# A change to a kernel

A Trainium2 kernel in raw Bass. Each change is traced through the code before it is run; then its result is given, and at the end why.

## The inputs

From the reference program:

~~~python
kernel_name = 'mk_adj_preln_d1_adj_r2_330335'
_drawn_inputs = setup_inputs
def setup_inputs(seed: int=0):
    np.random.seed(seed)
    _w = jnp.asarray
    def _rec_inputs():
        import jax
        import jax.numpy as jnp
        _gk = jax.random.key(seed)
        x = -0.003407 + 1.001 * jax.random.normal(jax.random.fold_in(_gk, 1), (64, 128, 128), jnp.float32)
        _a = jax.random.bernoulli(jax.random.fold_in(_gk, 2), 0.015625, (64, 128, 128))
        _a = jnp.logical_or(_a, jnp.swapaxes(_a, -1, -2))
        _a = jnp.logical_or(_a, jnp.eye(128, dtype=bool))
        _af = _a.astype(jnp.float32)
        _af = _af * jax.random.uniform(jax.random.fold_in(_gk, 3), (64, 128, 128), jnp.float32, 0.05, 1)
        adj = _af
        return (x, adj)
    x, adj = _rec_inputs()
    def _L0_gnn_setup():
        import jax, jax.numpy as jnp
        import numpy as np
        B, S, H, HID = (1, 512, 128, 128)
        LN_EPS = 1e-05
        def _layernorm(y, gamma, beta):
            mu = jnp.mean(y, axis=-1, keepdims=True)
            var = jnp.mean(jnp.square(y - mu), axis=-1, keepdims=True)
            return (y - mu) * jax.lax.rsqrt(var + LN_EPS) * gamma + beta
        key = jax.random.key(seed)
        ks = jax.random.split(key, 8)
        x = jax.random.normal(ks[0], (B, S, H), dtype=jnp.float32)
        adj = jax.random.uniform(ks[1], (B, S, S), dtype=jnp.float32)
        W1 = jax.random.normal(ks[2], (2 * H, HID), dtype=jnp.float32) / np.sqrt(2 * H)
        b1 = jnp.zeros((HID,), dtype=jnp.float32)
        W2 = jax.random.normal(ks[3], (HID, HID), dtype=jnp.float32) / np.sqrt(HID)
        b2 = jnp.zeros((HID,), dtype=jnp.float32)
        gamma = jnp.ones((HID,), dtype=jnp.float32)
        beta = jnp.zeros((HID,), dtype=jnp.float32)
        return {'x': x, 'adj': adj, 'W1': W1, 'b1': b1, 'W2': W2, 'b2': b2, 'gamma': gamma, 'beta': beta}
    _L0_gnn_all = _L0_gnn_setup()
    _L0_gnn_in = {k: v for k, v in _L0_gnn_all.items() if k in ('W1', 'b1', 'W2', 'b2', 'gamma', 'beta')}
    del _L0_gnn_all
    return {'x': x, 'adj': adj, 'L0_gnn_W1': _L0_gnn_in['W1'], 'L0_gnn_b1': _L0_gnn_in['b1'], 'L0_gnn_W2': _L0_gnn_in['W2'], 'L0_gnn_b2': _L0_gnn_in['b2'], 'L0_gnn_gamma': _L0_gnn_in['gamma'], 'L0_gnn_beta': _L0_gnn_in['beta']}
def setup_inputs(seed=0):
    import zlib
    import numpy as np
    out = dict(_drawn_inputs(seed))
    spreads = {'L0_gnn_b1': (0.0, 0.1),
     'L0_gnn_b2': (0.0, 0.1),
     'L0_gnn_gamma': (1.0, 0.2),
     'L0_gnn_beta': (0.0, 0.1)}
    factors = {}
    for name, (base, spread) in spreads.items():
        noise = np.random.default_rng([zlib.crc32(name.encode()), seed]).standard_normal(out[name].shape)
        drawn = base * np.exp(spread * noise) if base else spread * noise
        out[name] = jnp.asarray(drawn.astype(out[name].dtype))
    for name, factor in factors.items():
        out[name] = (out[name] * factor).astype(out[name].dtype)
    return out
~~~

## The kernel

This version passes the check below.

~~~python
import concourse.bass as bass
from concourse import mybir
from contextlib import ExitStack
def gnn_layer(nc, x, adj, w1, b1, w2, b2, gamma, beta, out):
    F32, F32R, F16, BF16, I32 = (mybir.dt.float32, mybir.dt.float32r, mybir.dt.float16,
                                 mybir.dt.bfloat16, mybir.dt.int32)
    ALU, ACT, AX = mybir.AluOpType, mybir.ActivationFunctionType, mybir.AxisListType
    BATCHES, NODES, FEAT = x.shape
    P = 128
    CHUNKS = 6
    EDGES = CHUNKS * P
    HALF = EDGES // 2
    WINDOWS = -(-NODES * NODES // EDGES)
    GB = 4
    GROUPS = BATCHES // GB
    BODY = 2 * GB
    HEAD = 2 * GB
    LOOPED = BATCHES - HEAD - BODY
    EPS = 1e-05
    assert NODES == P and FEAT == P and LOOPED % BODY == 0
    x_d = x.rearrange("b n f -> n b f")
    adj_d = adj.rearrange("b n m -> n b m")
    out_d = out.rearrange("b n f -> n b f")
    ctx = ExitStack()
    with ctx:
        def sb(name, shape, dt=F32):
            return ctx.enter_context(nc.sbuf_tensor(name, shape, dt))
        def pb(name, shape, dt=F32):
            return ctx.enter_context(nc.psum_tensor(name, shape, dt))
        def sem(name):
            return ctx.enter_context(nc.semaphore(name))
        ident = sb("ident", [P, P])
        before = sb("before", [P, P], BF16)
        upto = sb("upto", [P, P], BF16)
        minus_half = sb("minus_half", [P, CHUNKS])
        eps_x = sb("eps_x", [P, GB])
        eps_z = sb("eps_z", [P, CHUNKS])
        tri = sb("tri", [P, P])
        ones = sb("ones", [P, P], BF16)
        ones_f = sb("ones_f", [P, P])
        position_f = sb("position_f", [P, EDGES])
        position = sb("position", [P, EDGES], F16)
        number = sb("number", [P, EDGES], F16)
        number_col = sb("number_col", [P, CHUNKS])
        restart = sb("restart", [P, GB * P], BF16)
        w1_sb = sb("w1_sb", [P, 2 * P])
        b1_col = sb("b1_col", [P, 1])
        w2_in = sb("w2_in", [P, P])
        w2_c = sb("w2_c", [P, P])
        b2_all = sb("b2_all", [P, P])
        b2_c = sb("b2_c", [P, P])
        b2_part = sb("b2_part", [P, 3, P], BF16)
        b2_rest = sb("b2_rest", [P, 2, P])
        b2_rows = sb("b2_rows", [P, 3, P], BF16)
        b2_k = sb("b2_k", [P, P], BF16)
        mean_w = sb("mean_w", [P, 2])
        gamma_all = sb("gamma_all", [P, P])
        gamma_s = sb("gamma_s", [P, P])
        beta_all = sb("beta_all", [P, P])
        window = sb("window", [P, 1])
        most = sb("most", [P, GB])
        most_1 = sb("most_1", [P, 1])
        most_i = sb("most_i", [P, 1], I32)
        x_g = [sb(f"x_g{i}", [P, GB, P]) for i in range(2)]
        adj_g = [sb(f"adj_g{i}", [P, GB, P]) for i in range(2)]
        res_g = [sb(f"res_g{i}", [P, GB, P]) for i in range(2)]
        out_g = [sb(f"out_g{i}", [P, GB, P]) for i in range(2)]
        edge_g = [sb(f"edge_g{i}", [P, GB * P], BF16) for i in range(2)]
        rank_g = [sb(f"rank_g{i}", [P, GB * P]) for i in range(2)]
        count_g = sb("count_g", [P, GB], BF16)
        bound_g = [sb(f"bound_g{i}", [P, 2 * GB]) for i in range(2)]
        stats_g = sb("stats_g", [P, GB, 6])
        mv_g = [sb(f"mv_g{i}", [P, GB, 2]) for i in range(2)]
        rstd_g = [sb(f"rstd_g{i}", [P, GB]) for i in range(2)]
        degree_g = [sb(f"degree_g{i}", [P, GB]) for i in range(2)]
        r = sb("r", [P, P])
        rT = sb("rT", [P, P])
        numbers = [sb(f"numbers{i}", [P, P], F32R) for i in range(2)]
        past = sb("past", [P, EDGES], F16)
        src_hot = [sb(f"src_hot{i}", [P, EDGES], F32R) for i in range(2)]
        dst_hot = sb("dst_hot", [P, EDGES], F32R)
        proj_hi = [sb(f"proj_hi{i}", [P, 2 * P], F32R) for i in range(2)]
        proj_lo = [sb(f"proj_lo{i}", [P, 2 * P], F32R) for i in range(2)]
        table = [sb(f"table{i}", [P, 4 * P], F32R) for i in range(2)]
        hidden = sb("hidden", [P, EDGES])
        z_sb = [sb(f"z_sb{i}", [P, EDGES]) for i in range(2)]
        square = sb("square", [P, EDGES])
        sumsq = sb("sumsq", [P, CHUNKS])
        rstd = sb("rstd", [P, CHUNKS])
        own = sb("own", [P, EDGES], BF16)
        weight = [sb(f"weight{i}", [P, EDGES]) for i in range(4)]
        scaled = [sb(f"scaled{i}", [P, P]) for i in range(2)]
        xvar = sb("xvar", [P, GB])
        var = sb("var", [P, CHUNKS])
        beta_x = sb("beta_x", [P, P])
        bankA = pb("bankA", [P, 2, 512])
        bankZ = pb("bankZ", [P, 2, 512])
        bankW = pb("bankW", [P, CHUNKS, 2 * P])
        bankH = pb("bankH", [P, 512])
        edges_ps = bankA[:, :, 0:HALF]
        z_ps = bankZ[:, :, 0:HALF]
        out_ps = bankH[:, 0:P]
        bound_ps = bankH[:, 2 * P:2 * P + 2 * GB]
        xT_ps = bankH[:, 0:P]
        proj_ps = bankH[:, 0:2 * P]
        adjT_ps = bankH[:, 2 * P:3 * P]
        numT_ps = bankH[:, 3 * P:4 * P]
        def halves(t):
            return t.rearrange("p (a n) -> p a n", a=2)
        def chunk(t, k):
            return t[:, k * P:(k + 1) * P]
        def z_chunk(k):
            return bankZ[:, k // 3, (k % 3) * P:(k % 3 + 1) * P]
        r_done = sem("r_done")
        xT_done = sem("xT_done")
        rT_done = sem("rT_done")
        hi_done = sem("hi_done")
        lo_done = sem("lo_done")
        numbers_done = sem("numbers_done")
        past_done = sem("past_done")
        src_done = sem("src_done")
        tableT_done = sem("tableT_done")
        table_done = sem("table_done")
        adj_lo_done = sem("adj_lo_done")
        found_done = sem("found_done")
        dst_done = sem("dst_done")
        pre_done = sem("pre_done")
        hidden_done = sem("hidden_done")
        z_done = sem("z_done")
        sumsq_done = sem("sumsq_done")
        z_sb_done = sem("z_sb_done")
        var_done = sem("var_done")
        rstd_done = sem("rstd_done")
        rows_done = sem("rows_done")
        own_done = sem("own_done")
        weight_done = sem("weight_done")
        sum_done = sem("sum_done")
        scaled_done = sem("scaled_done")
        beta_done = sem("beta_done")
        base_done = sem("base_done")
        out_done = sem("out_done")
        edge_done = sem("edge_done")
        rank_done = sem("rank_done")
        count_done = sem("count_done")
        boundmm_done = sem("boundmm_done")
        bound_done = sem("bound_done")
        stats_done = sem("stats_done")
        mean_done = sem("mean_done")
        xvar_done = sem("xvar_done")
        xrstd_done = sem("xrstd_done")
        degree_done = sem("degree_done")
        x_in = [sem(f"x_in{i}") for i in range(2)]
        adj_in = [sem(f"adj_in{i}") for i in range(2)]
        res_in = [sem(f"res_in{i}") for i in range(2)]
        stored = [sem(f"stored{i}") for i in range(2)]
        params_in = sem("params_in")
        pool_set = sem("pool_set")
        const_set = sem("const_set")
        window_set = sem("window_set")
        flag_step = sem("flag_step")
        flag_set = sem("flag_set")
        block = ctx.enter_context(nc.Block())
        def reach(eng, s, value):
            if not isinstance(value, int) or value > 0:
                eng.wait_ge(s, value)
        def sweep(eng, step, done):
            for c in range(-3, HEAD):
                step(0, done, c, lambda b: 0 <= b < BATCHES)
            with eng.Fori(0, LOOPED - BODY + 1, BODY) as m:
                for c in range(HEAD, HEAD + BODY):
                    step(m, m + done, c, lambda b: True)
            for c in range(HEAD + LOOPED, BATCHES + GB):
                step(0, done, c, lambda b: 0 <= b < BATCHES)
        def sweeps(eng, make):
            sweep(eng, make(True), 0)
            if make.__name__ == "vector_steps":
                make.flag()
            eng.wait_ge(flag_set, 1)
            edges = eng.value_load(most_i[P - 1:P, 0:1], min_val=0, max_val=NODES * NODES)
            with eng.If(edges > EDGES):
                with eng.Fori(BATCHES, BATCHES * WINDOWS, BATCHES) as done:
                    if make.__name__ == "vector_steps":
                        make.advance(done)
                    sweep(eng, make(False), done)
        def groups_of(v, g):
            return (v // GB if isinstance(v, int) else v * 1 // GB) + g + 1
        def loads_of(v, g):
            return v * (16 // (2 * GB)) + 16 * (g // 2 + 1)
        @block.sync
        def _(sp):
            sp.dma_start(x_g[0][:, :, :], x_d[:, 0:GB, :]).then_inc(x_in[0], 16)
            sp.dma_start(adj_g[0][:, :, :], adj_d[:, 0:GB, :]).then_inc(adj_in[0], 16)
            for dst, src in ((w1_sb[:, 0:P], w1[0:P, :]), (w1_sb[:, P:2 * P], w1[P:2 * P, :]),
                             (b1_col[:, :], b1.rearrange("(k a) -> k a", a=1)), (w2_in[:, :], w2),
                             (b2_all[:, :], b2.partition_broadcast(P)),
                             (gamma_all[:, :], gamma.partition_broadcast(P)),
                             (beta_all[:, :], beta.partition_broadcast(P))):
                sp.dma_start(dst, src).then_inc(params_in, 16)
            def held(value):
                return value if isinstance(value, int) else sp.snap(value)
            def sync_steps(first):
                def step(m, v, c, live):
                    if c % GB == 3 and live(c - 4):
                        g = (c - 4) // GB
                        at = bass.ds(held(m + GB * g), GB)
                        sp.wait_ge(out_done, v + c - 4 + 1)
                        sp.dma_start(out_d[:, at, :], out_g[g % 2][:, :, :]).then_inc(stored[g % 2], 16)
                    g = c // GB + 1
                    if (c % GB == 0 or c == -3 and not first) and live(GB * g):
                        i = g % 2
                        at = bass.ds(held(m + GB * g), GB)
                        used = held(v + GB * (g - 1))
                        if not first:
                            used_out = held(v + GB * (g - 2) + GB)
                            last_store = held(loads_of(v, g) - 16 * GROUPS // 2)
                        if first:
                            reach(sp, base_done, used)
                        reach(sp, r_done, used)
                        reach(sp, tableT_done, used)
                        sp.dma_start(x_g[i][:, :, :], x_d[:, at, :]).then_inc(x_in[i], 16)
                        sp.dma_start(adj_g[i][:, :, :], adj_d[:, at, :]).then_inc(adj_in[i], 16)
                        if not first:
                            sp.wait_ge(stored[i], last_store)
                            sp.wait_ge(out_done, used_out)
                            sp.dma_start(res_g[i][:, :, :], out_d[:, at, :]).then_inc(res_in[i], 16)
                return step
            def all_stored(windows):
                for i in range(2):
                    sp.wait_ge(stored[i], 16 * (GROUPS // 2) * windows)
            sweep(sp, sync_steps(True), 0)
            all_stored(1)
            sp.wait_ge(flag_set, 1)
            edges = sp.value_load(most_i[P - 1:P, 0:1], min_val=0, max_val=NODES * NODES)
            with sp.If(edges > EDGES):
                with sp.Fori(BATCHES, BATCHES * WINDOWS, BATCHES) as done:
                    sweep(sp, sync_steps(False), done)
                all_stored(WINDOWS)
        @block.gpsimd
        def _(pool):
            pool.iota(position_f[:, :], [[1, EDGES]], base=0, channel_multiplier=0,
                      allow_small_or_imprecise_dtypes=True).then_inc(pool_set, 1)
            pool.iota(number_col[:, :], [[P, CHUNKS]], base=1, channel_multiplier=1,
                      allow_small_or_imprecise_dtypes=True).then_inc(pool_set, 1)
            pool.memset(ones_f[:, :], 1.0).then_inc(pool_set, 1)
            pool.memset(minus_half[:, :], -0.5).then_inc(pool_set, 1)
            pool.memset(eps_x[:, :], EPS).then_inc(pool_set, 1)
            pool.memset(eps_z[:, :], EPS * FEAT).then_inc(pool_set, 1)
            pool.wait_ge(pool_set, 6)
            for dst, op, base in ((ident, ALU.is_equal, 0), (tri, ALU.is_gt, 0)):
                pool.affine_select(out=dst[:, :], in_=ones_f[:, :], compare_op=op, fill=0.0, base=base,
                                   pattern=[[1, P]], channel_multiplier=-1).then_inc(pool_set, 1)
            def pool_steps(first):
                def step(m, v, c, live):
                    b = c
                    if live(b) and first:
                        g, k = b // GB, b % GB
                        pool.wait_ge(degree_done, (m // GB) + g + 1)
                        pool.wait_ge(x_in[g % 2], loads_of(v, g))
                        reach(pool, stored[g % 2], loads_of(v, g - 2))
                        reach(pool, base_done, v + b)
                        pool.tensor_tensor(beta_x[:, :], beta_all[:, :],
                                           degree_g[g % 2][:, k:k + 1].to_broadcast([P, P]),
                                           ALU.mult).then_inc(beta_done, 1)
                        pool.wait_ge(beta_done, v + b + 1)
                        pool.tensor_tensor(out_g[g % 2][:, k, :], x_g[g % 2][:, k, :], beta_x[:, :],
                                           ALU.add).then_inc(base_done, 1)
                    if live(c - 1):
                        b = c - 1
                        pool.wait_ge(sumsq_done, v + b + 1)
                        reach(pool, z_sb_done, v + b)
                        pool.tensor_tensor(var[:, :], sumsq[:, :], eps_z[:, :],
                                           ALU.add).then_inc(var_done, 1)
                        pool.wait_ge(var_done, v + b + 1)
                        pool.tensor_tensor(rstd[:, :], var[:, :], minus_half[:, :],
                                           ALU.pow).then_inc(rstd_done, 1)
                    b = c - 3
                    if live(b):
                        g, k = b // GB, b % GB
                        if first:
                            base = out_g[g % 2]
                            pool.wait_ge(base_done, v + b + 1)
                        else:
                            base = res_g[g % 2]
                            pool.wait_ge(res_in[g % 2], loads_of(v, g) - 16 * GROUPS // 2)
                            pool.wait_ge(stored[g % 2], loads_of(v, g - 2))
                        pool.wait_ge(scaled_done, v + b + 1)
                        pool.tensor_tensor(out_g[g % 2][:, k, :], base[:, k, :], scaled[b % 2][:, :],
                                           ALU.add).then_inc(out_done, 1)
                    if c % GB == 2 and live(c + 2):
                        g = (c + 2) // GB
                        pool.wait_ge(mean_done, groups_of(v, g))
                        reach(pool, xrstd_done, groups_of(v, g - 1))
                        pool.tensor_tensor(xvar[:, :], mv_g[g % 2][:, :, 1], eps_x[:, :],
                                           ALU.add).then_inc(xvar_done, 1)
                        pool.wait_ge(xvar_done, groups_of(v, g))
                        pool.tensor_tensor(rstd_g[g % 2][:, :], xvar[:, :], minus_half[:, 0:GB],
                                           ALU.pow).then_inc(xrstd_done, 1)
                return step
            sweeps(pool, pool_steps)
        @block.scalar
        def _(act):
            act.wait_ge(const_set, 1)
            def scalar_steps(first):
                def step(m, v, c, live):
                    if live(c + 1):
                        b = c + 1
                        act.wait_ge(xT_done, v + b + 1)
                        act.activation(rT[:, :], xT_ps, ACT.Copy).then_inc(rT_done, 1)
                    if live(c - 1):
                        b = c - 1
                        act.wait_ge(z_done, v + b + 1)
                        reach(act, rstd_done, v + b)
                        for k in range(CHUNKS):
                            last = act.activation(chunk(square, k), z_chunk(k), ACT.Square,
                                                  accum_out=sumsq[:, k:k + 1])
                        last.then_inc(sumsq_done, 1)
                    if live(c + 1):
                        b = c + 1
                        g, k = b // GB, b % GB
                        act.wait_ge(tableT_done, v + b + 1)
                        act.wait_ge(xrstd_done, groups_of(v, g))
                        act.activation(proj_hi[b % 2][:, :], proj_ps, ACT.Copy,
                                       scale=rstd_g[g % 2][:, k:k + 1]).then_inc(hi_done, 1)
                        act.activation(table[b % 2][:, 0:2 * P], bankH[:, 2 * P:4 * P], ACT.Copy)\
                           .then_inc(table_done, 1)
                    if live(c):
                        b = c
                        act.wait_ge(pre_done, v + b + 1)
                        act.activation(halves(hidden[:, :]), edges_ps, ACT.Relu, bias=b1_col[:, 0:1])\
                           .then_inc(hidden_done, 1)
                    if live(c - 1):
                        b = c - 1
                        act.wait_ge(rstd_done, v + b + 1)
                        reach(act, sum_done, v + b - 1)
                        for k in range(CHUNKS):
                            last = act.activation(chunk(z_sb[b % 2], k), z_chunk(k), ACT.Copy,
                                                  scale=rstd[:, k:k + 1])
                        last.then_inc(z_sb_done, 1)
                return step
            sweeps(act, scalar_steps)
        @block.vector
        def _(dve):
            made = [0]
            def then(ins):
                made[0] += 1
                ins.then_inc(window_set, 1)
                dve.wait_ge(window_set, made[0])
            then(dve.memset(restart[:, :], 1.0))
            dve.memset(ones[:, :], 1.0)
            dve.memset(window[:, :], 0.0)
            dve.memset(most[:, :], 0.0)
            for t in table:
                dve.memset(t[:, 3 * P:4 * P].bitcast(F32), 0.0)
            then(dve.memset(restart[:, :].rearrange("p (b n) -> p b n", b=GB)[:, :, 0:1], 0.0))
            dve.wait_ge(pool_set, 8)
            dve.tensor_copy(position[:, :], position_f[:, :])
            dve.tensor_scalar(number[:, :], position_f[:, :], 1.0, None, ALU.add)
            dve.tensor_copy(before[:, :], tri[:, :])
            then(dve.tensor_tensor(upto[:, :], tri[:, :], ident[:, :], ALU.add))
            dve.wait_ge(params_in, 16 * 7)
            dve.tensor_reduce(mean_w[:, 0:1], w2_in[:, :], AX.X, ALU.add)
            then(dve.tensor_reduce(mean_w[:, 1:2], b2_all[:, :], AX.X, ALU.add))
            then(dve.tensor_scalar(mean_w[:, :], mean_w[:, :], 1.0 / FEAT, None, ALU.mult))
            dve.tensor_scalar(w2_c[:, :], w2_in[:, :], mean_w[:, 0:1], None, ALU.subtract)
            then(dve.tensor_scalar(b2_c[:, :], b2_all[:, :], mean_w[:, 1:2], None, ALU.subtract))
            then(dve.tensor_copy(b2_part[:, 0, :], b2_c[:, :]))
            then(dve.tensor_tensor(b2_rest[:, 0, :], b2_c[:, :], b2_part[:, 0, :], ALU.subtract))
            then(dve.tensor_copy(b2_part[:, 1, :], b2_rest[:, 0, :]))
            then(dve.tensor_tensor(b2_rest[:, 1, :], b2_rest[:, 0, :], b2_part[:, 1, :], ALU.subtract))
            then(dve.tensor_copy(b2_part[:, 2, :], b2_rest[:, 1, :]))
            for n in range(3):
                last = dve.tensor_scalar(b2_rows[:, n, :], b2_part[:, n, :], ident[:, n:n + 1], None, ALU.mult)
            then(last)
            then(dve.tensor_tensor(b2_rows[:, 0, :], b2_rows[:, 0, :], b2_rows[:, 1, :], ALU.add))
            dve.tensor_tensor(b2_k[:, :], b2_rows[:, 0, :], b2_rows[:, 2, :], ALU.add)
            dve.tensor_scalar(gamma_s[:, :], gamma_all[:, :], float(FEAT) ** 0.5, None, ALU.mult)\
               .then_inc(const_set, 1)
            def vector_steps(first):
                def step(m, v, c, live):
                    if live(c - 3):
                        b = c - 3
                        dve.wait_ge(sum_done, v + b + 1)
                        reach(dve, out_done, v + b - 1)
                        dve.tensor_tensor(scaled[b % 2][:, :], out_ps, gamma_s[:, :],
                                          ALU.mult).then_inc(scaled_done, 1)
                    if c % GB == 3 and live(c + 1):
                        g = (c + 1) // GB
                        i = g % 2
                        dve.wait_ge(boundmm_done, groups_of(v, g))
                        if first:
                            dve.tensor_tensor(most[:, :], bound_ps[:, GB:2 * GB], most[:, :], ALU.max)\
                               .then_inc(flag_step, 1)
                        dve.tensor_scalar(bound_g[i][:, :], bound_ps, window[:, 0:1], None, ALU.subtract)\
                           .then_inc(bound_done, 1)
                    if live(c):
                        b = c
                        dve.wait_ge(found_done, v + b + 1)
                        dve.tensor_tensor(halves(dst_hot[:, :]), edges_ps, halves(number[:, :]),
                                          ALU.is_equal).then_inc(dst_done, 1)
                    if live(c - 1):
                        b = c - 1
                        dve.wait_ge(own_done, v + b + 1)
                        reach(dve, sum_done, v + b - 3)
                        dve.tensor_tensor(weight[b % 4][:, :].rearrange("p (k n) -> p k n", k=CHUNKS),
                                          bankW[:, :, 0:P],
                                          own[:, :].rearrange("p (k n) -> p k n", k=CHUNKS),
                                          ALU.mult).then_inc(weight_done, 1)
                    if c % GB == 2 and live(c + 2):
                        g = (c + 2) // GB
                        i = g % 2
                        dve.wait_ge(x_in[i], loads_of(v, g))
                        for k in range(GB):
                            last = dve.bn_stats(stats_g[:, k, :], x_g[i][:, k, :])
                        last.then_inc(stats_done, 1)
                    if live(c + 1):
                        b = c + 1
                        g, k = b // GB, b % GB
                        at = slice(k * P, (k + 1) * P)
                        first_edge = bound_g[g % 2][:, k:k + 1]
                        end_edge = bound_g[g % 2][:, GB + k:GB + k + 1]
                        dve.wait_ge(bound_done, groups_of(v, g))
                        dve.scalar_tensor_tensor(numbers[b % 2][:, :], rank_g[g % 2][:, at], first_edge,
                                                 edge_g[g % 2][:, at], ALU.add, ALU.mult)\
                           .then_inc(numbers_done, 1)
                        dve.tensor_scalar(past[:, :], position[:, :], end_edge, None, ALU.is_ge)\
                           .then_inc(past_done, 1)
                        dve.wait_ge(past_done, v + b + 1)
                        dve.scalar_tensor_tensor(src_hot[b % 2][:, :], position[:, :], first_edge,
                                                 past[:, :], ALU.is_ge, ALU.subtract)\
                           .then_inc(src_done, 1)
                    if c % GB == 1 and live(c + 3):
                        g = (c + 3) // GB
                        i = g % 2
                        dve.wait_ge(adj_in[i], loads_of(v, g))
                        dve.tensor_scalar(edge_g[i][:, :], adj_g[i][:, :, :].rearrange("p b n -> p (b n)"),
                                          0.0, None, ALU.not_equal).then_inc(edge_done, 1)
                        dve.wait_ge(edge_done, groups_of(v, g))
                        dve.tensor_tensor_scan(rank_g[i][:, :], restart[:, :], edge_g[i][:, :], 0.0,
                                               ALU.mult, ALU.add).then_inc(rank_done, 1)
                    if c % GB == 2 and live(c + 2):
                        g = (c + 2) // GB
                        i = g % 2
                        dve.wait_ge(stats_done, groups_of(v, g))
                        dve.wait_ge(rank_done, groups_of(v, g))
                        dve.tensor_copy(count_g[:, :], rank_g[i][:, P - 1:GB * P:P]).then_inc(count_done, 1)
                        for k in range(GB):
                            last = dve.bn_aggr(mv_g[i][:, k, :], stats_g[:, k, :])
                        last.then_inc(mean_done, 1)
                    if c % GB == 3 and live(c + 1) and first:
                        g = (c + 1) // GB
                        dve.tensor_reduce(degree_g[g % 2][:, :], adj_g[g % 2][:, :, :], AX.X, ALU.add)\
                           .then_inc(degree_done, 1)
                    if live(c + 1):
                        b = c + 1
                        g, k = b // GB, b % GB
                        dve.wait_ge(table_done, v + b + 1)
                        dve.scalar_tensor_tensor(proj_lo[b % 2][:, :], proj_ps, rstd_g[g % 2][:, k:k + 1],
                                                 proj_hi[b % 2][:, :].bitcast(F32), ALU.mult, ALU.subtract)\
                           .then_inc(lo_done, 1)
                        dve.tensor_tensor(table[b % 2][:, 2 * P:3 * P], adjT_ps,
                                          table[b % 2][:, 0:P].bitcast(F32), ALU.subtract)\
                           .then_inc(adj_lo_done, 1)
                    if live(c + 2):
                        b = c + 2
                        g, k = b // GB, b % GB
                        dve.wait_ge(mean_done, groups_of(v, g))
                        reach(dve, xT_done, v + b)
                        dve.tensor_scalar(r[:, :], x_g[g % 2][:, k, :], mv_g[g % 2][:, k, 0:1], 0.0,
                                          ALU.subtract, ALU.max).then_inc(r_done, 1)
                    if live(c):
                        b = c
                        dve.wait_ge(rows_done, v + b + 1)
                        dve.tensor_tensor(own[:, :].rearrange("p (k n) -> p k n", k=CHUNKS),
                                          bankW[:, :, P:2 * P],
                                          number_col[:, :].unsqueeze(2).to_broadcast([P, CHUNKS, P]),
                                          ALU.is_equal).then_inc(own_done, 1)
                return step
            def flag():
                dve.wait_ge(flag_step, GROUPS)
                dve.tensor_reduce(most_1[:, :], most[:, :], AX.X, ALU.max).then_inc(flag_step, 1)
                dve.wait_ge(flag_step, GROUPS + 1)
                dve.tensor_copy(most_i[:, :], most_1[:, :]).then_inc(flag_set, 1)
            sweep(dve, vector_steps(True), 0)
            flag()
            dve.wait_ge(flag_set, 1)
            edges = dve.value_load(most_i[P - 1:P, 0:1], min_val=0, max_val=NODES * NODES)
            with dve.If(edges > EDGES):
                with dve.Fori(BATCHES, BATCHES * WINDOWS, BATCHES) as done:
                    dve.wait_ge(bound_done, groups_of(done, -1))
                    dve.tensor_scalar(window[:, :], window[:, :], float(EDGES), None, ALU.add)
                    sweep(dve, vector_steps(False), done)
        @block.tensor
        def _(pe):
            pe.wait_ge(const_set, 1)
            def tensor_steps(first):
                def step(m, v, c, live):
                    if live(c):
                        b = c
                        pe.wait_ge(src_done, v + b + 1)
                        pe.wait_ge(numbers_done, v + b + 1)
                        reach(pe, hidden_done, v + b)
                        for a in range(2):
                            last = pe.matmul(bankA[:, a, 0:HALF], numbers[b % 2][:, :],
                                             src_hot[b % 2][:, a * HALF:(a + 1) * HALF], start=True, stop=True)
                        last.then_inc(found_done, 1)
                    if live(c + 1):
                        b = c + 1
                        pe.wait_ge(r_done, v + b + 1)
                        reach(pe, lo_done, v + b)
                        reach(pe, adj_lo_done, v + b)
                        reach(pe, scaled_done, v + b - 3)
                        if b % GB == 0:
                            pe.wait_ge(bound_done, groups_of(v, b // GB))
                        pe.transpose(xT_ps, r[:, :], ident[:, :]).then_inc(xT_done, 1)
                    if live(c - 1):
                        b = c - 1
                        pe.wait_ge(hidden_done, v + b + 1)
                        reach(pe, z_sb_done, v + b)
                        for a in range(2):
                            pe.matmul(bankZ[:, a, 0:HALF].rearrange("p (k n) -> p k n", n=P), ones[:, :],
                                      b2_k[:, :].unsqueeze(1).to_broadcast([P, HALF // P, P]),
                                      start=True, stop=False, skip_group_check=True)
                            for k in range(3 * a, 3 * a + 3):
                                last = pe.matmul(z_chunk(k), chunk(hidden, k), w2_c[:, :],
                                                 start=False, stop=True, skip_group_check=True)
                        last.then_inc(z_done, 1)
                    if live(c + 1):
                        b = c + 1
                        g, k = b // GB, b % GB
                        pe.wait_ge(rT_done, v + b + 1)
                        pe.matmul(proj_ps, rT[:, :], w1_sb[:, :], start=True, stop=True)
                        pe.wait_ge(numbers_done, v + b + 1)
                        pe.wait_ge(adj_in[g % 2], loads_of(v, g))
                        pe.transpose(adjT_ps, adj_g[g % 2][:, k, :], ident[:, :])
                        pe.transpose(numT_ps, numbers[b % 2][:, :].bitcast(F32), ident[:, :])\
                          .then_inc(tableT_done, 1)
                    if live(c):
                        b = c
                        pe.wait_ge(dst_done, v + b + 1)
                        pe.wait_ge(lo_done, v + b + 1)
                        for n, (t, at, hot) in enumerate(
                                ((proj_hi, 0, src_hot[b % 2]), (proj_lo, 0, src_hot[b % 2]),
                                 (proj_hi, P, dst_hot), (proj_lo, P, dst_hot))):
                            for a in range(2):
                                last = pe.matmul(bankA[:, a, 0:HALF], t[b % 2][:, at:at + P],
                                                 hot[:, a * HALF:(a + 1) * HALF], start=(n == 0), stop=(n == 3))
                        last.then_inc(pre_done, 1)
                    if live(c):
                        b = c
                        pe.wait_ge(adj_lo_done, v + b + 1)
                        reach(pe, weight_done, v + b)
                        for k in range(CHUNKS):
                            for n in range(2):
                                last = pe.matmul(bankW[:, k, :], chunk(dst_hot, k),
                                                 table[b % 2][:, 2 * n * P:2 * (n + 1) * P],
                                                 start=(n == 0), stop=(n == 1))
                        last.then_inc(rows_done, 1)
                    if c % GB == 2 and live(c + 2):
                        g = (c + 2) // GB
                        pe.wait_ge(count_done, groups_of(v, g))
                        reach(pe, adj_lo_done, v + max(c + 2, 0))
                        reach(pe, scaled_done, v + max(c - 2, 0))
                        pe.matmul(bound_ps[:, 0:GB], before[:, :], count_g[:, :], start=True, stop=True)
                        pe.matmul(bound_ps[:, GB:2 * GB], upto[:, :], count_g[:, :], start=True, stop=True)\
                          .then_inc(boundmm_done, 1)
                    if live(c - 2):
                        b = c - 2
                        reach(pe, adj_lo_done, v + min(b + 4, BATCHES))
                        reach(pe, scaled_done, v + b)
                        pe.wait_ge(weight_done, v + b + 1)
                        pe.wait_ge(z_sb_done, v + b + 1)
                        for k in range(CHUNKS):
                            last = pe.matmul(out_ps, chunk(weight[b % 4], k), chunk(z_sb[b % 2], k),
                                             start=(k == 0), stop=(k == CHUNKS - 1))
                        last.then_inc(sum_done, 1)
                return step
            sweeps(pe, tensor_steps)
_INS = ['x', 'adj', 'L0_gnn_W1', 'L0_gnn_b1', 'L0_gnn_W2', 'L0_gnn_b2', 'L0_gnn_gamma', 'L0_gnn_beta']
def kernel(**inputs):
    import numpy as _np
    import concourse.bacc as _bacc
    from concourse import mybir as _mybir
    from concourse.bass_utils import run_bass_kernel_spmd as _run
    nc = _bacc.Bacc("TRN2", target_bir_lowering=False, num_devices=1)
    arrays, args = {}, []
    for name in _INS:
        a = _np.ascontiguousarray(inputs[name])
        arrays[f"in_{name}"] = a
        args.append(nc.dram_tensor(f"in_{name}", a.shape, _mybir.dt.from_np(a.dtype), kind="ExternalInput").ap())
    out = nc.dram_tensor("out", inputs["x"].shape, _mybir.dt.float32, kind="ExternalOutput").ap()
    gnn_layer(nc, *args, out)
    r = _run(nc, [arrays], core_ids=[0])
    return r.results[0]["out"]
~~~

## The check

Each version is built for the chip and then run in the instruction-level simulator with its race detector on. The run must end, and the outputs must be finite and agree with the reference within bounds. A version can fail by a data race, a semaphore race, a deadlock, NaN or inf, wrong values, a read of memory that it has not written, or a refusal by the build. The simulator fills memory that was never written with NaN and refuses most reads of bytes that still belong to an earlier tile.

## Change 1, to the kernel above

~~~diff
--- before.py
+++ after.py
@@ -38,7 +38,6 @@
         tri = sb("tri", [P, P])
         ones = sb("ones", [P, P], BF16)
         ones_f = sb("ones_f", [P, P])
-        position_f = sb("position_f", [P, EDGES])
         position = sb("position", [P, EDGES], F16)
         number = sb("number", [P, EDGES], F16)
         number_col = sb("number_col", [P, CHUNKS])
@@ -92,6 +91,7 @@
         scaled = [sb(f"scaled{i}", [P, P]) for i in range(2)]
         xvar = sb("xvar", [P, GB])
         var = sb("var", [P, CHUNKS])
+        scratch = sb("scratch", [P, GB])
         beta_x = sb("beta_x", [P, P])
         bankA = pb("bankA", [P, 2, 512])
         bankZ = pb("bankZ", [P, 2, 512])
@@ -126,9 +126,9 @@
         dst_done = sem("dst_done")
         pre_done = sem("pre_done")
         hidden_done = sem("hidden_done")
-        z_done = sem("z_done")
+        z_done = [sem(f"z_done{a}") for a in range(2)]
         sumsq_done = sem("sumsq_done")
-        z_sb_done = sem("z_sb_done")
+        z_sb_done = [sem(f"z_sb_done{a}") for a in range(2)]
         var_done = sem("var_done")
         rstd_done = sem("rstd_done")
         rows_done = sem("rows_done")
@@ -237,7 +237,7 @@
                 all_stored(WINDOWS)
         @block.gpsimd
         def _(pool):
-            pool.iota(position_f[:, :], [[1, EDGES]], base=0, channel_multiplier=0,
+            pool.iota(position[:, :], [[1, EDGES]], base=0, channel_multiplier=0,
                       allow_small_or_imprecise_dtypes=True).then_inc(pool_set, 1)
             pool.iota(number_col[:, :], [[P, CHUNKS]], base=1, channel_multiplier=1,
                       allow_small_or_imprecise_dtypes=True).then_inc(pool_set, 1)
@@ -254,6 +254,8 @@
                     b = c
                     if live(b) and first:
                         g, k = b // GB, b % GB
+                        if b == 0:
+                            pool.wait_ge(params_in, 16 * 7)
                         pool.wait_ge(degree_done, (m // GB) + g + 1)
                         pool.wait_ge(x_in[g % 2], loads_of(v, g))
                         reach(pool, stored[g % 2], loads_of(v, g - 2))
@@ -267,7 +269,7 @@
                     if live(c - 1):
                         b = c - 1
                         pool.wait_ge(sumsq_done, v + b + 1)
-                        reach(pool, z_sb_done, v + b)
+                        reach(pool, z_sb_done[1], v + b)
                         pool.tensor_tensor(var[:, :], sumsq[:, :], eps_z[:, :],
                                            ALU.add).then_inc(var_done, 1)
                         pool.wait_ge(var_done, v + b + 1)
@@ -299,7 +301,8 @@
             sweeps(pool, pool_steps)
         @block.scalar
         def _(act):
-            act.wait_ge(const_set, 1)
+            act.wait_ge(pool_set, 6)
+            act.activation(scratch[:, :], eps_x[:, :], ACT.Copy)
             def scalar_steps(first):
                 def step(m, v, c, live):
                     if live(c + 1):
@@ -308,11 +311,12 @@
                         act.activation(rT[:, :], xT_ps, ACT.Copy).then_inc(rT_done, 1)
                     if live(c - 1):
                         b = c - 1
-                        act.wait_ge(z_done, v + b + 1)
                         reach(act, rstd_done, v + b)
-                        for k in range(CHUNKS):
-                            last = act.activation(chunk(square, k), z_chunk(k), ACT.Square,
-                                                  accum_out=sumsq[:, k:k + 1])
+                        for a in range(2):
+                            act.wait_ge(z_done[a], v + b + 1)
+                            for k in range(3 * a, 3 * a + 3):
+                                last = act.activation(chunk(square, k), z_chunk(k), ACT.Square,
+                                                      accum_out=sumsq[:, k:k + 1])
                         last.then_inc(sumsq_done, 1)
                     if live(c + 1):
                         b = c + 1
@@ -325,6 +329,8 @@
                            .then_inc(table_done, 1)
                     if live(c):
                         b = c
+                        if first and c == 0:
+                            act.wait_ge(params_in, 16 * 7)
                         act.wait_ge(pre_done, v + b + 1)
                         act.activation(halves(hidden[:, :]), edges_ps, ACT.Relu, bias=b1_col[:, 0:1])\
                            .then_inc(hidden_done, 1)
@@ -332,10 +338,11 @@
                         b = c - 1
                         act.wait_ge(rstd_done, v + b + 1)
                         reach(act, sum_done, v + b - 1)
-                        for k in range(CHUNKS):
-                            last = act.activation(chunk(z_sb[b % 2], k), z_chunk(k), ACT.Copy,
-                                                  scale=rstd[:, k:k + 1])
-                        last.then_inc(z_sb_done, 1)
+                        for a in range(2):
+                            for k in range(3 * a, 3 * a + 3):
+                                last = act.activation(chunk(z_sb[b % 2], k), z_chunk(k), ACT.Copy,
+                                                      scale=rstd[:, k:k + 1])
+                            last.then_inc(z_sb_done[a], 1)
                 return step
             sweeps(act, scalar_steps)
         @block.vector
@@ -353,30 +360,44 @@
                 dve.memset(t[:, 3 * P:4 * P].bitcast(F32), 0.0)
             then(dve.memset(restart[:, :].rearrange("p (b n) -> p b n", b=GB)[:, :, 0:1], 0.0))
             dve.wait_ge(pool_set, 8)
-            dve.tensor_copy(position[:, :], position_f[:, :])
-            dve.tensor_scalar(number[:, :], position_f[:, :], 1.0, None, ALU.add)
+            dve.tensor_scalar(number[:, :], position[:, :], 1.0, None, ALU.add)
             dve.tensor_copy(before[:, :], tri[:, :])
-            then(dve.tensor_tensor(upto[:, :], tri[:, :], ident[:, :], ALU.add))
-            dve.wait_ge(params_in, 16 * 7)
-            dve.tensor_reduce(mean_w[:, 0:1], w2_in[:, :], AX.X, ALU.add)
-            then(dve.tensor_reduce(mean_w[:, 1:2], b2_all[:, :], AX.X, ALU.add))
-            then(dve.tensor_scalar(mean_w[:, :], mean_w[:, :], 1.0 / FEAT, None, ALU.mult))
-            dve.tensor_scalar(w2_c[:, :], w2_in[:, :], mean_w[:, 0:1], None, ALU.subtract)
-            then(dve.tensor_scalar(b2_c[:, :], b2_all[:, :], mean_w[:, 1:2], None, ALU.subtract))
-            then(dve.tensor_copy(b2_part[:, 0, :], b2_c[:, :]))
-            then(dve.tensor_tensor(b2_rest[:, 0, :], b2_c[:, :], b2_part[:, 0, :], ALU.subtract))
-            then(dve.tensor_copy(b2_part[:, 1, :], b2_rest[:, 0, :]))
-            then(dve.tensor_tensor(b2_rest[:, 1, :], b2_rest[:, 0, :], b2_part[:, 1, :], ALU.subtract))
-            then(dve.tensor_copy(b2_part[:, 2, :], b2_rest[:, 1, :]))
-            for n in range(3):
-                last = dve.tensor_scalar(b2_rows[:, n, :], b2_part[:, n, :], ident[:, n:n + 1], None, ALU.mult)
-            then(last)
-            then(dve.tensor_tensor(b2_rows[:, 0, :], b2_rows[:, 0, :], b2_rows[:, 1, :], ALU.add))
-            dve.tensor_tensor(b2_k[:, :], b2_rows[:, 0, :], b2_rows[:, 2, :], ALU.add)
-            dve.tensor_scalar(gamma_s[:, :], gamma_all[:, :], float(FEAT) ** 0.5, None, ALU.mult)\
-               .then_inc(const_set, 1)
+            dve.tensor_tensor(upto[:, :], tri[:, :], ident[:, :], ALU.add).then_inc(const_set, 1)
+            def parameters():
+                dve.wait_ge(params_in, 16 * 7)
+                dve.tensor_reduce(mean_w[:, 0:1], w2_in[:, :], AX.X, ALU.add)
+                then(dve.tensor_reduce(mean_w[:, 1:2], b2_all[:, :], AX.X, ALU.add))
+                then(dve.tensor_scalar(mean_w[:, :], mean_w[:, :], 1.0 / FEAT, None, ALU.mult))
+                dve.tensor_scalar(w2_c[:, :], w2_in[:, :], mean_w[:, 0:1], None, ALU.subtract)
+                then(dve.tensor_scalar(b2_c[:, :], b2_all[:, :], mean_w[:, 1:2], None, ALU.subtract))
+                then(dve.tensor_copy(b2_part[:, 0, :], b2_c[:, :]))
+                then(dve.tensor_tensor(b2_rest[:, 0, :], b2_c[:, :], b2_part[:, 0, :], ALU.subtract))
+                then(dve.tensor_copy(b2_part[:, 1, :], b2_rest[:, 0, :]))
+                then(dve.tensor_tensor(b2_rest[:, 1, :], b2_rest[:, 0, :], b2_part[:, 1, :], ALU.subtract))
+                then(dve.tensor_copy(b2_part[:, 2, :], b2_rest[:, 1, :]))
+                for n in range(3):
+                    last = dve.tensor_scalar(b2_rows[:, n, :], b2_part[:, n, :], ident[:, n:n + 1], None, ALU.mult)
+                then(last)
+                then(dve.tensor_tensor(b2_rows[:, 0, :], b2_rows[:, 0, :], b2_rows[:, 1, :], ALU.add))
+                dve.tensor_tensor(b2_k[:, :], b2_rows[:, 0, :], b2_rows[:, 2, :], ALU.add)
+                dve.tensor_scalar(gamma_s[:, :], gamma_all[:, :], float(FEAT) ** 0.5, None, ALU.mult)\
+                   .then_inc(const_set, 1)
+            def number_edges(v, b):
+                g, k = b // GB, b % GB
+                at = slice(k * P, (k + 1) * P)
+                first_edge = bound_g[g % 2][:, k:k + 1]
+                end_edge = bound_g[g % 2][:, GB + k:GB + k + 1]
+                dve.wait_ge(bound_done, groups_of(v, g))
+                dve.scalar_tensor_tensor(numbers[b % 2][:, :], rank_g[g % 2][:, at], first_edge,
+                                         edge_g[g % 2][:, at], ALU.add, ALU.mult)\
+                   .then_inc(numbers_done, 1)
+                reach(dve, src_done, v + b)
+                dve.tensor_scalar(past[:, :], position[:, :], end_edge, None, ALU.is_ge)\
+                   .then_inc(past_done, 1)
             def vector_steps(first):
                 def step(m, v, c, live):
+                    if c % GB != 3 and live(c + 1):
+                        number_edges(v, c + 1)
                     if live(c - 3):
                         b = c - 3
                         dve.wait_ge(sum_done, v + b + 1)
@@ -392,6 +413,7 @@
                                .then_inc(flag_step, 1)
                         dve.tensor_scalar(bound_g[i][:, :], bound_ps, window[:, 0:1], None, ALU.subtract)\
                            .then_inc(bound_done, 1)
+                        number_edges(v, c + 1)
                     if live(c):
                         b = c
                         dve.wait_ge(found_done, v + b + 1)
@@ -415,15 +437,7 @@
                     if live(c + 1):
                         b = c + 1
                         g, k = b // GB, b % GB
-                        at = slice(k * P, (k + 1) * P)
                         first_edge = bound_g[g % 2][:, k:k + 1]
-                        end_edge = bound_g[g % 2][:, GB + k:GB + k + 1]
-                        dve.wait_ge(bound_done, groups_of(v, g))
-                        dve.scalar_tensor_tensor(numbers[b % 2][:, :], rank_g[g % 2][:, at], first_edge,
-                                                 edge_g[g % 2][:, at], ALU.add, ALU.mult)\
-                           .then_inc(numbers_done, 1)
-                        dve.tensor_scalar(past[:, :], position[:, :], end_edge, None, ALU.is_ge)\
-                           .then_inc(past_done, 1)
                         dve.wait_ge(past_done, v + b + 1)
                         dve.scalar_tensor_tensor(src_hot[b % 2][:, :], position[:, :], first_edge,
                                                  past[:, :], ALU.is_ge, ALU.subtract)\
@@ -467,6 +481,8 @@
                         reach(dve, xT_done, v + b)
                         dve.tensor_scalar(r[:, :], x_g[g % 2][:, k, :], mv_g[g % 2][:, k, 0:1], 0.0,
                                           ALU.subtract, ALU.max).then_inc(r_done, 1)
+                    if first and c == 0:
+                        parameters()
                     if live(c):
                         b = c
                         dve.wait_ge(rows_done, v + b + 1)
@@ -503,30 +519,33 @@
                             last = pe.matmul(bankA[:, a, 0:HALF], numbers[b % 2][:, :],
                                              src_hot[b % 2][:, a * HALF:(a + 1) * HALF], start=True, stop=True)
                         last.then_inc(found_done, 1)
-                    if live(c + 1):
-                        b = c + 1
-                        pe.wait_ge(r_done, v + b + 1)
-                        reach(pe, lo_done, v + b)
-                        reach(pe, adj_lo_done, v + b)
-                        reach(pe, scaled_done, v + b - 3)
-                        if b % GB == 0:
-                            pe.wait_ge(bound_done, groups_of(v, b // GB))
-                        pe.transpose(xT_ps, r[:, :], ident[:, :]).then_inc(xT_done, 1)
-                    if live(c - 1):
-                        b = c - 1
-                        pe.wait_ge(hidden_done, v + b + 1)
-                        reach(pe, z_sb_done, v + b)
-                        for a in range(2):
+                    for a in range(2):
+                        if live(c - 1):
+                            b = c - 1
+                            if first and b == 0:
+                                pe.wait_ge(const_set, 2)
+                            pe.wait_ge(hidden_done, v + b + 1)
+                            reach(pe, z_sb_done[a], v + b)
                             pe.matmul(bankZ[:, a, 0:HALF].rearrange("p (k n) -> p k n", n=P), ones[:, :],
                                       b2_k[:, :].unsqueeze(1).to_broadcast([P, HALF // P, P]),
                                       start=True, stop=False, skip_group_check=True)
                             for k in range(3 * a, 3 * a + 3):
                                 last = pe.matmul(z_chunk(k), chunk(hidden, k), w2_c[:, :],
                                                  start=False, stop=True, skip_group_check=True)
-                        last.then_inc(z_done, 1)
+                            last.then_inc(z_done[a], 1)
+                        if live(c + 1) and a == 0:
+                            b = c + 1
+                            pe.wait_ge(r_done, v + b + 1)
+                            reach(pe, adj_lo_done, v + b)
+                            reach(pe, scaled_done, v + b - 3)
+                            if b % GB == 0:
+                                pe.wait_ge(bound_done, groups_of(v, b // GB))
+                            pe.transpose(xT_ps, r[:, :], ident[:, :]).then_inc(xT_done, 1)
                     if live(c + 1):
                         b = c + 1
                         g, k = b // GB, b % GB
+                        if first and b == 0:
+                            pe.wait_ge(params_in, 16 * 7)
                         pe.wait_ge(rT_done, v + b + 1)
                         pe.matmul(proj_ps, rT[:, :], w1_sb[:, :], start=True, stop=True)
                         pe.wait_ge(numbers_done, v + b + 1)
@@ -568,7 +587,7 @@
                         reach(pe, adj_lo_done, v + min(b + 4, BATCHES))
                         reach(pe, scaled_done, v + b)
                         pe.wait_ge(weight_done, v + b + 1)
-                        pe.wait_ge(z_sb_done, v + b + 1)
+                        pe.wait_ge(z_sb_done[1], v + b + 1)
                         for k in range(CHUNKS):
                             last = pe.matmul(out_ps, chunk(weight[b % 4], k), chunk(z_sb[b % 2], k),
                                              start=(k == 0), stop=(k == CHUNKS - 1))
~~~

### Trace

1. Hunks in order.
- `position_f` goes. `iota` writes `position` (F16) directly.
- `scratch` [P, GB] is new.
- `z_done` and `z_sb_done` become pairs, one per half of `bankZ`.
- Pool waits `params_in` at b == 0, and its z_sb wait uses index 1.
- ACT waits `pool_set` 6 in place of `const_set` 1 and runs a Copy into `scratch`. Square and z_sb run by halves. ACT waits `params_in` at c == 0.
- DVE raises `const_set` at `upto`. The weight preparation becomes `parameters()`, called at c == 0. `number_edges` moves the `numbers` and `past` writes to the head of the step, or after `bound_g` when c % 4 == 3.
- PE runs z half 0, xT, z half 1, and drops `reach(pe, lo_done, v + b)`. It waits `const_set` 2 and `params_in` on first use.

2. Names and space. The old list held one waiter for `z_done` (ACT) and four users of `z_sb_done` (pool, ACT, PE z, PE sum); all are indexed now. SBUF loses 3072 bytes per partition and gains 16. Two more semaphores stay below the 256 on the core, of which some are reserved.

3. Is `position` right and ready? Its largest value is 767, exact in F16, and `number` reaches 768, also exact. DVE waits `pool_set` 8 before reading either `position` or `tri`. The old `then` after `upto` also made `number` and `before` visible to DVE. Does anything replace it before `dst_hot` reads `number` at c = 0? At c = -3 (-3 % 4 == 1, live(0)) DVE waits `edge_done`, raised by its own later instruction. The DVE queue is FIFO, so `number` has landed.

4. The ACT prologue. `eps_x` is the fifth of six Pool writes, and Pool itself stops at `pool.wait_ge(pool_set, 6)` before the seventh, so a count of 6 means exactly those six. `scratch` has no reader. What did `const_set` shield on ACT? Only `b1_col` is parameter data, and `act.wait_ge(params_in, 16 * 7)` precedes the first Relu. The `table` memset covers 3P:4P while ACT writes 0:2P, so they do not overlap.

5. With `first` True, c == 0 is a Python integer seen once, in the unrolled head (-3..7); the Fori bodies use 8..15 and the tail starts at 56. So `made` counts straight through and no `then` sits in a hardware loop. Readers: `b2_k` and `w2_c` are first used at c = 1 after `pe.wait_ge(const_set, 2)`, whose increment sits on `gamma_s`, behind them in DVE order. `w1_sb` is read at c = -1 after PE's `params_in` wait. `beta_all` is read by Pool at b = 0 after its wait. `gamma_s` is read by DVE at c = 3, with `past_done` waits of later DVE work in between. The value 112 is the full count of all seven DMAs, so no partial count is trusted.
`ident`, `before`, `upto` and `ones` reach PE through `const_set` 1, because DVE had waited `pool_set` 8.

6. `number_edges`, by hand. c = -1: `c % GB` is 3, so the call comes after `bound_g[0]` is written, and it waits `bound_done` 1. c = 0: the head call makes b = 1 in `numbers[1]`, and `reach(dve, src_done, 1)` was met at c = -1. c = 1: b = 2 rewrites `numbers[0]`. Are its readers done? The found matmul of b = 0 was waited by DVE at c = 0 (`found_done` 1). The numT transpose of b = 0 lies behind `table_done` 1, waited at c = -1. Generally the readers of batch c-1 were closed at steps c-1 and c-2, so moving the write ahead of this step's `found_done` wait is harmless; found(c) reads the other slot.
`past` has one buffer: src_hot(b-1) reads it, and `src_done` v + b orders the rewrite. In a middle trip, m = 16, c = 9, the waits are `src_done` 26 and `past_done` 27, both from DVE's own earlier issues. In the tail, c = 62 makes b = 63, and c = 63 makes nothing.
`rank_g` and `edge_g` for the group were finished under `rank_done` at the preceding c % 4 == 2.

7. Is `src_hot` still guarded? Its write stays behind the dst step's `found_done` for batch c, and PE issues that found after pre(c-1), the last reader of that slot.

8. The dropped `lo_done` wait. xT(c+1) overwrites `bankH[:, 0:P]`, read by proj_lo(c). `reach(pe, adj_lo_done, v + b)` with b = c+1 needs the adj_lo of batch c, which DVE issues directly after proj_lo(c). The Trainium skill's PSUM page states that the VectorE queue is strict FIFO, so adj_lo complete means proj_lo complete. ACT's reads of the same bank precede through `table_done`. Scaled(c-3) is held by `scaled_done` v + c - 2, and a bound read by `bound_done` when b % 4 == 0.

9. Halved `bankZ`. Each `a` is 512 fp32, one 2 KiB bank by the Trainium skill's PSUM page, and chunks 0-2 and 3-5 split exactly there. Square on half 0 may run while PE writes half 1: different banks. PE's next half-0 write waits `z_sb_done[0]` v + b, after both Square and the scaled copy of that half; ACT reading half 1 meanwhile touches the other bank. The bias matmul with start=True clears only its own bank, so the other half's sums are intact.

10. Other readers behind the split. `hidden` rewritten by Relu(c): ACT has waited both `z_done[0]` and `z_done[1]` for c-1 in Square, so PE has read all six chunks. That wait also still covers `proj_hi` and `table` rewrites. Pool's `rstd` rewrite waits `z_sb_done[1]`, raised behind half 0 in ACT order, and PE's sum waits the same one. `sumsq` keeps its `rstd_done` guard.

11. Can the new PE order lock? At PE step c, z half 0 needs hidden(c-1) and z_sb(c-2), both from ACT step c-1. Those need pre(c-1) from PE step c-1, sum(c-4) from PE step c-2, and rstd(c-2) from Pool. None needs xT(c+1). ACT step c begins with rT(c+1), and xT precedes half 1 on PE; half 1 needs hidden(c-1) and z_sb(c-2) again. xT needs r(c+1) and adj_lo(c) from DVE step c-1, scaled(c-3) from the head of DVE step c, and at c % 4 == 3 bound from there too; scaled(c-3) waits sum(c-3) of PE step c-1. Every edge points back. `parameters()` waits only on DMAs. At c = -1 no z is live, yet the a == 0 branch still issues xT.

12. Later windows. `first` is False there, so no parameter waits repeat; `v = m + done` keeps the counts of 64 per window aligned for the new semaphores, which rise once per batch per half.

13. Weighing: no fault found. The riskiest new access is xT(c+1) over `proj_ps` without `lo_done`; `reach(pe, adj_lo_done, v + b)` closes it with DVE's FIFO order. Next is the early write of `numbers`, closed by the preceding step's `found_done`. The forecast is a pass.

Verdict before the run: it passes the check (chance of passing: 90 in 100).

### Result

The version passed the check.

## Why change 1 passed

A near version failed with a data race:

~~~text
RaceCondition: Single-core race (core 0)
READ(beta_all) without proper synchronization with prior op WRITE(beta_all) that updates params_in to 112, but this READ only waited on params_in >= 0. The prior op is SDMA packets on HWDGE queue of SP (qSPDynamicHW) engines 0,1,2,3,4,5,6,7,8,9,10,11,12,13,14,15 (#8 on engine 0).
Prior Instruction I-60 :  SP DMACopy out=[dt.float32@beta_all_set:[[128, 128], [1, 128]]] in=[dt.float32@in_L0_gnn_beta_set:[[0, 128], [1, 128]]] queue=qSPDynamicHW mode=Copy oob_is_err=True cce_op=AluOpType.bypass single_packet=False ant_dge_precooked=True  update:S[params_in]+=16
[cut]
~~~

From that version to this one (the hunks that bear on the fault; 4 others are left out):

~~~diff
--- before.py
+++ after.py
@@ -255,4 +255,6 @@
                     if live(b) and first:
                         g, k = b // GB, b % GB
+                        if b == 0:
+                            pool.wait_ge(params_in, 16 * 7)
                         pool.wait_ge(degree_done, (m // GB) + g + 1)
                         pool.wait_ge(x_in[g % 2], loads_of(v, g))
~~~

The near version broke at `beta_all`. Its DMA raises `params_in`, and Pool reads it in the first `beta_x` product.

In the kernel before the change DVE ran `dve.wait_ge(params_in, 16 * 7)` before any step. Pool's `degree_done` wait therefore carried that order indirectly. After the change DVE takes the parameter wait inside `parameters()`, called at c == 0, while it raises `degree_done` to 1 at c = -1. Pool's other waits there, such as `x_in`, say nothing about the seven parameter loads.

The new `if b == 0: pool.wait_ge(params_in, 16 * 7)` supplies the missing order. One wait before the first read suffices, because `beta_all` is not written again.

The near version lacked that line. Its message names the pair outright: READ(beta_all) against the DMA write "that updates params_in to 112", with the read having waited only on "params_in >= 0".

The deciding rule comes from the message and the DMA page: a reader must be ordered after the full completion count. Here seven loads of 16 make 112.

The trace in hindsight. The forecast was right. Step 5 decided it: it names the `beta_all` read "by Pool at b = 0 after its wait" and recounts 112 as all seven DMAs. It does not trace that `degree_done` no longer carries the order, and step 13 ranks the `bankH` overwrite as riskiest instead. The near run points at `beta_all`.

Step 11 is false in "`parameters()` waits only on DMAs". It also waits on `window_set`, through ten `then(...)` calls; DVE's own preceding instructions raise that semaphore, so no deadlock follows.

The pass settles, for the simulator and the paths that these inputs run, the dropped `lo_done` wait, the early `numbers` write and the halved `bankZ`. Behaviour on a chip was not run.

To carry over. When a wait on input loads is moved later on one engine, list every other engine that reads those loads and had its order only through that engine's later semaphores; each needs, before its first read, a wait for the full count or a wait that still carries that order indirectly.
